# Moving the second fill's row gathers from the plain embedding table to the joined table, with the matching changes to gather order, pacing and linear-term bookkeeping

A Trainium2 kernel in raw Bass, reviewed for correctness before it was run.

## The reference

~~~python
import numpy as np
import jax
import jax.numpy as jnp
def _softmax(x, axis=-1):
    return jax.nn.softmax(x, axis=axis)
def _gelu(x):
    return jax.nn.gelu(x, approximate=True)
def _silu(x):
    return jax.nn.silu(x)
def _sigmoid(x):
    return jax.nn.sigmoid(x)
def _layernorm(x, axis=-1, eps=1e-05):
    m = jnp.mean(x, axis=axis, keepdims=True)
    v = jnp.var(x, axis=axis, keepdims=True)
    return (x - m) / jnp.sqrt(v + eps)
def _scatter_add(tgt, idx, src, axis=0):
    return tgt.at[idx].add(src)
def _segment_sum(src, seg, n):
    return jax.ops.segment_sum(src, seg, n)
kernel_name = 'mk_rec_standalone_d1_rec_r8_4e0ca1'
def setup_inputs(seed: int=0):
    np.random.seed(seed)
    _w = jnp.asarray
    def _rec_inputs():
        import jax
        import jax.numpy as jnp
        _rk = jax.random.key(seed)
        r_x = jnp.stack([jax.random.randint(jax.random.fold_in(jax.random.fold_in(_rk, 1), 0), (2048,), 72, 99964, jnp.int32), jax.random.randint(jax.random.fold_in(jax.random.fold_in(_rk, 1), 1), (2048,), 78, 99917, jnp.int32), jax.random.randint(jax.random.fold_in(jax.random.fold_in(_rk, 1), 2), (2048,), 131, 99898, jnp.int32), jax.random.randint(jax.random.fold_in(jax.random.fold_in(_rk, 1), 3), (2048,), 78, 99862, jnp.int32), jax.random.randint(jax.random.fold_in(jax.random.fold_in(_rk, 1), 4), (2048,), 17, 99945, jnp.int32), jax.random.randint(jax.random.fold_in(jax.random.fold_in(_rk, 1), 5), (2048,), 152, 99949, jnp.int32), jax.random.randint(jax.random.fold_in(jax.random.fold_in(_rk, 1), 6), (2048,), 81, 99775, jnp.int32), jax.random.randint(jax.random.fold_in(jax.random.fold_in(_rk, 1), 7), (2048,), 79, 99885, jnp.int32), jax.random.randint(jax.random.fold_in(jax.random.fold_in(_rk, 1), 8), (2048,), 71, 99987, jnp.int32), jax.random.randint(jax.random.fold_in(jax.random.fold_in(_rk, 1), 9), (2048,), 29, 99954, jnp.int32), jax.random.randint(jax.random.fold_in(jax.random.fold_in(_rk, 1), 10), (2048,), 28, 99945, jnp.int32), jax.random.randint(jax.random.fold_in(jax.random.fold_in(_rk, 1), 11), (2048,), 55, 99939, jnp.int32), jax.random.randint(jax.random.fold_in(jax.random.fold_in(_rk, 1), 12), (2048,), 18, 99907, jnp.int32), jax.random.randint(jax.random.fold_in(jax.random.fold_in(_rk, 1), 13), (2048,), 3, 99946, jnp.int32), jax.random.randint(jax.random.fold_in(jax.random.fold_in(_rk, 1), 14), (2048,), 6, 99946, jnp.int32), jax.random.randint(jax.random.fold_in(jax.random.fold_in(_rk, 1), 15), (2048,), 190, 99935, jnp.int32), jax.random.randint(jax.random.fold_in(jax.random.fold_in(_rk, 1), 16), (2048,), 96, 99865, jnp.int32), jax.random.randint(jax.random.fold_in(jax.random.fold_in(_rk, 1), 17), (2048,), 20, 99964, jnp.int32), jax.random.randint(jax.random.fold_in(jax.random.fold_in(_rk, 1), 18), (2048,), 45, 99917, jnp.int32), jax.random.randint(jax.random.fold_in(jax.random.fold_in(_rk, 1), 19), (2048,), 32, 99942, jnp.int32), jax.random.randint(jax.random.fold_in(jax.random.fold_in(_rk, 1), 20), (2048,), 1, 99938, jnp.int32), jax.random.randint(jax.random.fold_in(jax.random.fold_in(_rk, 1), 21), (2048,), 5, 99978, jnp.int32), jax.random.randint(jax.random.fold_in(jax.random.fold_in(_rk, 1), 22), (2048,), 1, 12483, jnp.int32), jax.random.randint(jax.random.fold_in(jax.random.fold_in(_rk, 1), 23), (2048,), 131, 99973, jnp.int32), jax.random.randint(jax.random.fold_in(jax.random.fold_in(_rk, 1), 24), (2048,), 46, 99986, jnp.int32), jax.random.randint(jax.random.fold_in(jax.random.fold_in(_rk, 1), 25), (2048,), 11, 12488, jnp.int32), jax.random.randint(jax.random.fold_in(jax.random.fold_in(_rk, 1), 26), (2048,), 22, 99973, jnp.int32), jax.random.randint(jax.random.fold_in(jax.random.fold_in(_rk, 1), 27), (2048,), 33, 99714, jnp.int32), jax.random.randint(jax.random.fold_in(jax.random.fold_in(_rk, 1), 28), (2048,), 39, 99987, jnp.int32), jax.random.randint(jax.random.fold_in(jax.random.fold_in(_rk, 1), 29), (2048,), 97, 99990, jnp.int32), jax.random.randint(jax.random.fold_in(jax.random.fold_in(_rk, 1), 30), (2048,), 15, 99971, jnp.int32), jax.random.randint(jax.random.fold_in(jax.random.fold_in(_rk, 1), 31), (2048,), 14, 99990, jnp.int32)], axis=0)
        return r_x
    r_x = _rec_inputs()
    def _L0_rec_setup():
        import jax, jax.numpy as jnp
        import numpy as np
        F = 32
        B = 256
        K = 64
        H = 64
        VOCAB = 12500
        key = jax.random.key(seed)
        ks = jax.random.split(key, 7)
        x = jax.random.randint(ks[0], (F, B), 0, VOCAB)
        emb_v = jax.random.normal(ks[1], (VOCAB, K), jnp.float32) * 0.05
        at_w = jax.random.normal(ks[2], (K, H), jnp.float32) * 0.1
        at_b = jnp.zeros((H,), jnp.float32)
        at_h = jax.random.normal(ks[3], (H, 1), jnp.float32) * 0.1
        p = jax.random.normal(ks[4], (K, 1), jnp.float32) * 0.1
        w0 = jnp.zeros((), jnp.float32)
        w1 = jax.random.normal(ks[5], (VOCAB, 1), jnp.float32) * 0.05
        return {'x': x, 'emb_v': emb_v, 'at_w': at_w, 'at_b': at_b, 'at_h': at_h, 'p': p, 'w0': w0, 'w1': w1}
    _L0_rec_all = _L0_rec_setup()
    _L0_rec_in = {k: v for k, v in _L0_rec_all.items() if k in ('emb_v', 'at_w', 'at_b', 'at_h', 'p', 'w0', 'w1')}
    del _L0_rec_all
    return {'r_x': r_x, 'L0_rec_emb_v': _L0_rec_in['emb_v'], 'L0_rec_at_w': _L0_rec_in['at_w'], 'L0_rec_at_b': _L0_rec_in['at_b'], 'L0_rec_at_h': _L0_rec_in['at_h'], 'L0_rec_p': _L0_rec_in['p'], 'L0_rec_w0': _L0_rec_in['w0'], 'L0_rec_w1': _L0_rec_in['w1']}
def reference(r_x, L0_rec_emb_v, L0_rec_at_w, L0_rec_at_b, L0_rec_at_h, L0_rec_p, L0_rec_w0, L0_rec_w1):
    import jax
    import jax.numpy as jnp
    def _L0_rec_ref(x, emb_v, at_w, at_b, at_h, p, w0, w1):
        import jax, jax.numpy as jnp
        import numpy as np
        F = 32
        B = 256
        K = 64
        H = 64
        VOCAB = 12500
        V = emb_v[x]
        iu, ju = np.triu_indices(F, k=1)
        VV = V[iu] * V[ju]
        hid = jax.nn.relu(jnp.einsum('pbk,kh->pbh', VV, at_w) + at_b)
        score = jnp.einsum('pbh,ho->pbo', hid, at_h)
        pooled = jnp.sum(VV * score, axis=0)
        at_fm_score = pooled @ p
        fm1 = w0 + jnp.sum(w1[x], axis=0)
        logit = at_fm_score + fm1
        prob = jax.nn.sigmoid(logit)
        return prob
    y = _L0_rec_ref(r_x, L0_rec_emb_v, L0_rec_at_w, L0_rec_at_b, L0_rec_at_h, L0_rec_p, L0_rec_w0, L0_rec_w1)
    return y
_drawn_inputs = setup_inputs
def setup_inputs(seed=0):
    import zlib
    import numpy as np
    out = dict(_drawn_inputs(seed))
    spreads = {'L0_rec_at_b': (0.0, 0.8)}
    factors = {'L0_rec_emb_v': 5.784,
     'L0_rec_at_w': 8.0,
     'L0_rec_at_h': 8.0,
     'L0_rec_p': 7.795,
     'L0_rec_w1': 7.883}
    for name, (base, spread) in spreads.items():
        noise = np.random.default_rng([zlib.crc32(name.encode()), seed]).standard_normal(out[name].shape)
        drawn = base * np.exp(spread * noise) if base else spread * noise
        out[name] = jnp.asarray(drawn.astype(out[name].dtype))
    for name, factor in factors.items():
        out[name] = (out[name] * factor).astype(out[name].dtype)
    return out
~~~

## The kernel before

This version passed the check below.

~~~python
import itertools
from contextlib import ExitStack
import concourse.bass as bass
from concourse import mybir
FIELDS, BATCH, EMB, HID, VOCAB = 32, 2048, 64, 64, 12500
QUARTERS = 4
NB = BATCH // QUARTERS
NM = NB // QUARTERS
FILL_M = 4
FILLS = NM // FILL_M
GROUP = FILL_M * QUARTERS
TILES = 2 * FILL_M
GATHERS = 2 * TILES
STEPS = FIELDS // 4
ROUNDS = 2 * STEPS
PAIRS = FIELDS - 1
COLS = GROUP * PAIRS
BANK = GROUP * FIELDS
V_ROW, X_ROW = FIELDS + 1, PAIRS + 2
ORDER = [(s, g) for s in range(STEPS) for g in range(2)]
FIRST_ORDER = [(s, g) for g in range(2) for s in range(STEPS // 2)] + ORDER[ROUNDS // 2:]
TURN_BEFORE, LATE_TURN = 6, 12
LATE_FILLS = (1, 2)
LOOP_BEFORE = 2
SCORED_AFTER = {5: (-1, (6, 7)), 11: (0, (0, 1, 2)), 15: (0, (3, 4, 5))}
LAST_STEPS = (6, 7)
X_SLOTS, H_SLOTS, Z_SLOTS = 4, 8, 3
RAW_SLOT = 4
HALF_FIELDS = FIELDS // 2
ROW = EMB + 1
EMB_AT, W1_AT = (1, 0), (0, EMB)
JOINT = EMB + 2
RUN = VOCAB // 128 // 4 * 4
PIECES = 4
PIECE = RUN // PIECES
MAIN = 128 * RUN
TAIL_RUN = 53
PLAIN_FILLS = 2
TAIL = (VOCAB - MAIN) // TAIL_RUN
COPIES = 2
GROUP_AFTER = (0, 3, 7, 10)
LANES, HELD_FILLS = 4, 2
def segments(s):
    low = 2 * s
    return [(low, low + 1, low + 1, PAIRS - low), (HALF_FIELDS + low, HALF_FIELDS - 1, 0, low + 1)]
def run_of(tile, offset, dims):
    return bass.AP(tile.tensor, offset, [list(tile.ap[0])] + dims)
def turn_before(t):
    return LATE_TURN if isinstance(t, int) and t in LATE_FILLS else TURN_BEFORE
def z_slot(t, r):
    return (r if r < turn_before(t) else r + 1) % Z_SLOTS
TURN_SLOT = TURN_BEFORE % Z_SLOTS
def z_before(t, r):
    if r == 2:
        return -3
    if r < 2:
        return r - 2
    return r - 2 if turn_before(t) <= r < turn_before(t) + 2 else r - 3
def afm_kernel(nc, r_x, emb_v, at_w, at_b, at_h, p, w0, w1, out):
    fp32, bf16 = mybir.dt.float32, mybir.dt.bfloat16
    int32, uint32 = mybir.dt.int32, mybir.dt.uint32
    ALU = mybir.AluOpType
    ACT = mybir.ActivationFunctionType
    AX = mybir.AxisListType
    table = nc.dram_tensor("table", (COPIES * VOCAB, JOINT), fp32, kind="Internal").ap()
    ctx = ExitStack()
    with ctx:
        def sb(name, shape, dt=fp32):
            return ctx.enter_context(nc.sbuf_tensor(name, shape, dt))
        def ps(name, shape):
            return ctx.enter_context(nc.psum_tensor(name, shape, fp32))
        def sem(name):
            return ctx.enter_context(nc.semaphore(name))
        w_sb = sb("w_sb", [128, HID])
        vectors = sb("vectors", [3, 128])
        columns = sb("columns", [128, 3])
        bias, pcol, hcol = [columns[:, n:n + 1] for n in range(3)]
        pmask = sb("pmask", [128, 2])
        w0_sb = sb("w0_sb", [QUARTERS, 1])
        ident = sb("ident", [128, 128])
        score_w = sb("score_w", [128, STEPS, FIELDS])
        zeros = sb("zeros", [128, BANK], bf16)
        upper = sb("upper", [128, FIELDS])
        jrow_i = sb("jrow_i", [128, FIELDS], int32)
        prow_i = sb("prow_i", [128, 1], int32)
        step_i = sb("step_i", [128, STEPS, FIELDS // STEPS, STEPS], int32)
        own_step = sb("own_step", [128, STEPS, FIELDS])
        bits_i = sb("bits_i", [128, 4], int32)
        row_i = sb("row_i", [128, 1])
        row_q = sb("row_q", [128, 1])
        first_half = sb("first_half", [128, 1])
        upper_first = sb("upper_first", [128, FIELDS])
        lower_last = sb("lower_last", [128, HALF_FIELDS])
        pick_Q = sb("pick_Q", [128, QUARTERS])
        pick = sb("pick", [128, 2 * QUARTERS - 1])
        idx_raw = sb("idx_raw", [128, NB], int32)
        idx = sb("idx", [128, NB], uint32)
        joint_idx = sb("joint_idx", [128, NB], uint32)
        odd_row = sb("odd_row", [128, 1], int32)
        copy_at = sb("copy_at", [128, 1])
        raw_w1 = sb("raw_w1", [128, RUN])
        joined = sb("joined", [128, RUN, JOINT])
        tail = sb("tail", [TAIL, TAIL_RUN, JOINT])
        tail_w1 = sb("tail_w1", [TAIL, TAIL_RUN])
        rows = [sb(f"rows{i}", [128, TILES, 2, ROW]) for i in range(2)]
        V_tile = [sb(f"V{i}", [128, 2 * GROUP, V_ROW]) for i in range(2)]
        V = [v[:, :, 0:FIELDS] for v in V_tile]
        pV = sb("pV", [128, 2 * GROUP, 2, 2, FIELDS // 2])
        X = sb("X", [128, X_SLOTS, 2, 2 * GROUP, X_ROW])
        H = sb("H", [128, H_SLOTS, 2, 2 * COLS])
        raw = H[:, RAW_SLOT:H_SLOTS, :, :].rearrange("p s h c -> p (s h c)")[:, 0:RUN * EMB].rearrange("p (r e) -> p r e", e=EMB)
        gram = [sb(f"gram{i}", [128, GROUP, FIELDS]) for i in range(2)]
        gram_last = sb("gram_last", [128, GROUP, HALF_FIELDS])
        prod = sb("prod", [128, GROUP, FIELDS])
        idx_wrap, idx_sum = [z[:, :, :].rearrange("p b j -> p (b j)") for z in (gram[0], prod)]
        part = sb("part", [128, FILLS * GROUP])
        w1_all = sb("w1_all", [128, QUARTERS, NM])
        y_sb = sb("y_sb", [QUARTERS, QUARTERS, NM])
        warm = sb("warm", [QUARTERS, 1])
        Z = ps("Z", [128, Z_SLOTS, 2, BANK])
        SG = [ps(f"SG{i}", [128, GROUP, FIELDS]) for i in range(2)]
        logit = Z[0:QUARTERS, 0:2, :, 0:NM].rearrange("a s h m -> a (s h) m")
        idx_loaded = sem("idx_loaded")
        idx_chain = sem("idx_chain")
        idx_ready = sem("idx_ready")
        w1_loaded = sem("w1_loaded")
        raw_loaded = [sem(f"raw_loaded{k}") for k in range(PIECES)]
        rows_joined = [sem(f"rows_joined{k}") for k in range(PIECES)]
        tail_loaded = sem("tail_loaded")
        w1_joined = sem("w1_joined")
        table_stored = sem("table_stored")
        copy_chain = sem("copy_chain")
        spread_ready = sem("spread_ready")
        w_loaded = sem("w_loaded")
        vectors_loaded = sem("vectors_loaded")
        columns_ready = sem("columns_ready")
        columns_kept = sem("columns_kept")
        w0_loaded = sem("w0_loaded")
        zeros_ready = sem("zeros_ready")
        iotas_ready = sem("iotas_ready")
        mask_chain = sem("mask_chain")
        consts_ready = sem("consts_ready")
        pmask_ready = sem("pmask_ready")
        score_w_cleared = sem("score_w_cleared")
        ident_cleared = sem("ident_cleared")
        ident_ready = sem("ident_ready")
        w1_first = sem("w1_first")
        rows_landed = [sem(f"rows_landed{lane}") for lane in range(LANES)]
        first_turned = sem("first_turned")
        first_v = sem("first_v")
        rows_gathered = [sem(f"rows_gathered{i}") for i in range(2)]
        rows_turned = sem("rows_turned")
        w1_kept = sem("w1_kept")
        v_ready = sem("v_ready")
        pv_ready = sem("pv_ready")
        x_ready = sem("x_ready")
        z_ready = sem("z_ready")
        hid_ready = sem("hid_ready")
        scored = sem("scored")
        gram_ready = sem("gram_ready")
        gram_halves = sem("gram_halves")
        gram_masked = sem("gram_masked")
        prod_ready = sem("prod_ready")
        part_ready = sem("part_ready")
        sigmoid_loaded = sem("sigmoid_loaded")
        logit_ready = sem("logit_ready")
        y_ready = sem("y_ready")
        y_stored = sem("y_stored")
        block = ctx.enter_context(nc.Block())
        def over_fills(eng, fill):
            fill(0, 0, True, False)
            fill(1, 1, False, False)
            fill(2, 0, False, False)
            with eng.Fori(3, FILLS - 2, 2) as t:
                fill(t, 1, False, False)
                fill(t + 1, 0, False, False)
            fill(FILLS - 1, (FILLS - 1) % 2, False, True)
        def gathered(t, parity):
            return 16 * GATHERS // 2 * (t - parity - HELD_FILLS + 2)
        def landed(gathers):
            return 16 * gathers // LANES
        def piece(dram, k):
            return dram[0:MAIN, :].rearrange("(p r) k -> p r k", p=128)[:, k * PIECE:(k + 1) * PIECE, :]
        def last_rows(dram):
            return dram[MAIN:VOCAB, :].rearrange("(p r) k -> p r k", r=TAIL_RUN)
        def load_idx(eng, q):
            eng.dma_start(idx_raw[q * FIELDS:(q + 1) * FIELDS, :], r_x[:, q * NB:(q + 1) * NB]).then_inc(idx_loaded, 16)
        def load_piece(eng, k):
            eng.dma_start(raw[:, k * PIECE:(k + 1) * PIECE, :], piece(emb_v, k)).then_inc(raw_loaded[k], 16)
        def copy(n):
            return table[n * VOCAB:(n + 1) * VOCAB, :]
        def store_piece(eng, n, k):
            eng.dma_start(piece(copy(n), k), joined[:, k * PIECE:(k + 1) * PIECE, :]).then_inc(table_stored, 16)
        def store_tail(eng, n):
            eng.dma_start(last_rows(copy(n)), tail[:, :, :]).then_inc(table_stored, 16)
        @block.sync
        def _(sp):
            for q in range(QUARTERS // 2):
                load_idx(sp, q)
            for k in range(PIECES):
                load_piece(sp, k)
            sp.dma_start(tail[:, :, 1:1 + EMB], last_rows(emb_v)).then_inc(tail_loaded, 16)
            sp.dma_start(w0_sb[:, :], w0.to_broadcast([QUARTERS, 1])).then_inc(w0_loaded, 16)
            sp.wait_ge(w1_joined, 4)
            for k in range(PIECES):
                sp.wait_ge(rows_joined[k], 1)
                for n in range(COPIES):
                    store_piece(sp, n, k)
            sp.wait_ge(tail_loaded, 16)
            for n in range(COPIES):
                store_tail(sp, n)
            sp.wait_ge(y_ready, 1)
            sp.dma_start(out.rearrange("(q a m) o -> a q (m o)", q=QUARTERS, a=QUARTERS), y_sb[:, :, :]).then_inc(y_stored, 16)
            sp.wait_ge(y_stored, 16)
        @block.gpsimd
        def _(pool):
            nc.gpsimd.iota(prow_i[:, :], pattern=[[0, 1]], base=0, channel_multiplier=1)
            nc.gpsimd.iota(step_i[:, :, :, :], pattern=[[1, STEPS], [0, FIELDS // STEPS], [-1, STEPS]], base=0,
                           channel_multiplier=0)
            nc.gpsimd.iota(jrow_i[:, :], pattern=[[1, FIELDS]], base=0, channel_multiplier=0).then_inc(iotas_ready, 1)
            nc.gpsimd.memset(ident[:, :], 0.0).then_inc(ident_cleared, 1)
            pool.wait_ge(ident_cleared, 1)
            nc.gpsimd.affine_select(out=ident[:, :], in_=ident[:, :], compare_op=ALU.not_equal, fill=1.0, base=0,
                                    pattern=[[-1, 128]], channel_multiplier=1).then_inc(ident_ready, 1)
            flat = table.rearrange("v (k o) -> (v k) o", o=1)
            def gather(t, paced=False):
                joint, held = t >= PLAIN_FILLS, t < HELD_FILLS
                source, at_rows = (flat, joint_idx) if joint else (emb_v, idx)
                for g in range(2):
                    for m in range(FILL_M):
                        if paced and g == 0 and m == 0:
                            pool.wait_ge(gram_ready, t - 1)
                        elif paced and m % 2 == 0:
                            pool.wait_ge(z_ready, ROUNDS * (t - 2) + GROUP_AFTER[2 * g + m // 2])
                        for half in range(2):
                            n = GATHERS * t + 2 * (FILL_M * g + m) + half
                            if held and n >= LANES:
                                pool.wait_ge(rows_landed[n % LANES], 16 * (n // LANES))
                            col = (2 * half + g) * NM + t * FILL_M + m
                            c0, c1 = (0, ROW) if joint else (EMB_AT[half], EMB_AT[half] + EMB)
                            arrived = rows_landed[n % LANES] if held else rows_gathered[t % 2]
                            pool.indirect_dma_start(out=rows[t % 2][:, g * FILL_M + m, half, c0:c1], out_offset=None,
                                                    in_=source,
                                                    in_offset=bass.IndirectOffsetOnAxis(ap=at_rows[:, col:col + 1], axis=0)
                                                    ).then_inc(arrived, 16)
            plain_w1 = [(Q, n) for n in range(PLAIN_FILLS * FILL_M) for Q in range(QUARTERS)]
            def gather_w1(Q, n):
                at = bass.IndirectOffsetOnAxis(ap=idx[:, Q * NM + n:Q * NM + n + 1], axis=0)
                pool.indirect_dma_start(out=w1_all[:, Q, n:n + 1], out_offset=None, in_=w1, in_offset=at
                                        ).then_inc(w1_first, 16)
            pool.wait_ge(idx_ready, 1)
            gather(0)
            pool.wait_ge(idx_ready, 2)
            gather(1)
            pool.wait_ge(spread_ready, 1)
            pool.wait_ge(table_stored, 16 * COPIES * (PIECES + 1))
            pool.wait_ge(first_turned, 2)
            gather(2)
            for t in range(3, FILLS):
                pool.wait_ge(rows_turned, t - 2)
                if t - 2 >= PLAIN_FILLS:
                    pool.wait_ge(w1_kept, 2 * (t - 1 - PLAIN_FILLS))
                gather(t, paced=True)
            for Q, n in plain_w1:
                gather_w1(Q, n)
        @block.vector
        def _(dve):
            nc.vector.memset(zeros[:, :], 0.0).then_inc(zeros_ready, 1)
            for tile in V_tile:
                nc.vector.memset(tile[:, :, FIELDS:V_ROW], 0.0)
            dve.wait_ge(idx_loaded, 16 * QUARTERS)
            for k, (m0, m1) in enumerate(((0, FILL_M), (FILL_M, NM))):
                raws, wrap, total, ok = [z[:, :].rearrange("p (a m) -> p a m", a=QUARTERS)[:, :, m0:m1]
                                         for z in (idx_raw, idx_wrap, idx_sum, idx)]
                nc.vector.tensor_scalar(wrap, raws, 0.0, float(VOCAB), ALU.is_lt, ALU.mult).then_inc(idx_chain, 1)
                dve.wait_ge(idx_chain, 2 * k + 1)
                nc.vector.tensor_tensor(total, raws, wrap, ALU.add).then_inc(idx_chain, 1)
                dve.wait_ge(idx_chain, 2 * k + 2)
                nc.vector.tensor_scalar(ok, total, 0.0, float(VOCAB - 1), ALU.max, ALU.min).then_inc(idx_ready, 1)
            dve.wait_ge(idx_ready, 2)
            for half in range(2):
                cols = slice(half * 2 * NM, (half + 1) * 2 * NM)
                nc.vector.tensor_scalar(joint_idx[:, cols], idx[:, cols], float(JOINT), float(half), ALU.mult, ALU.add
                                        ).then_inc(idx_ready, 1)
            dve.wait_ge(columns_ready, 1)
            nc.vector.tensor_copy(columns[:, :], Z[:, 0, 0, 0:3]).then_inc(columns_kept, 1)
            nc.vector.memset(score_w[:, :, :], 0.0).then_inc(score_w_cleared, 1)
            nc.vector.memset(pick[:, :], 0.0).then_inc(mask_chain, 1)
            dve.wait_ge(iotas_ready, 1)
            dve.wait_ge(mask_chain, 1)
            nc.vector.memset(pick[:, QUARTERS - 1:QUARTERS], 1.0)
            nc.vector.tensor_scalar(bits_i[:, 0:1], prow_i[:, :], 15, 1, ALU.bitwise_and, ALU.logical_shift_left)
            nc.vector.tensor_scalar(bits_i[:, 1:2], prow_i[:, :], 4, 1, ALU.logical_shift_right, ALU.bitwise_and)
            nc.vector.tensor_scalar(bits_i[:, 2:3], prow_i[:, :], 4, 2, ALU.logical_shift_right, ALU.bitwise_and)
            nc.vector.tensor_scalar(bits_i[:, 3:4], prow_i[:, :], 6, None, ALU.logical_shift_right).then_inc(mask_chain, 1)
            nc.vector.tensor_scalar(odd_row[:, :], prow_i[:, :], 1, None, ALU.bitwise_and).then_inc(copy_chain, 1)
            dve.wait_ge(copy_chain, 1)
            nc.vector.tensor_scalar(copy_at[:, :], odd_row[:, :], float(VOCAB * JOINT), None, ALU.mult).then_inc(copy_chain, 1)
            dve.wait_ge(copy_chain, 2)
            dve.wait_ge(idx_ready, 4)
            spread = joint_idx[:, :].rearrange("p (a m) -> p a m", m=NM)[:, :, PLAIN_FILLS * FILL_M:NM]
            nc.vector.tensor_scalar(spread, spread, copy_at[:, 0:1], None, ALU.add).then_inc(spread_ready, 1)
            dve.wait_ge(mask_chain, 2)
            nc.vector.tensor_tensor(row_i[:, :], bits_i[:, 0:1], bits_i[:, 1:2], ALU.add)
            nc.vector.tensor_tensor(row_q[:, :], bits_i[:, 2:3], bits_i[:, 3:4], ALU.add).then_inc(mask_chain, 1)
            dve.wait_ge(mask_chain, 3)
            nc.vector.tensor_scalar(upper[:, :], jrow_i[:, :], row_i[:, :], None, ALU.is_gt)
            nc.vector.tensor_scalar(first_half[:, :], row_i[:, :], float(HALF_FIELDS), None, ALU.is_lt)
            nc.vector.tensor_scalar(lower_last[:, :], jrow_i[:, HALF_FIELDS:FIELDS], row_i[:, :], None, ALU.is_lt)
            nc.vector.tensor_scalar(own_step[:, :, :], step_i[:, :, :, :].rearrange("p s a e -> p s (a e)"), 0.0, None,
                                    ALU.is_equal)
            nc.vector.tensor_scalar(pick_Q[:, :], jrow_i[:, 0:QUARTERS], row_q[:, :], None, ALU.is_equal).then_inc(mask_chain, 1)
            nc.vector.memset(pmask[:, :], 0.0).then_inc(mask_chain, 1)
            dve.wait_ge(mask_chain, 4)
            nc.vector.tensor_scalar(upper_first[:, :], upper[:, :], first_half[:, :], None, ALU.mult).then_inc(mask_chain, 1)
            def loaded_consts():
                dve.wait_ge(mask_chain, 6)
                dve.wait_ge(columns_kept, 1)
                for half in range(2):
                    rng = slice(64 * half, 64 * half + 64)
                    last = nc.vector.tensor_copy(pmask[rng, half:half + 1], pcol[rng, :])
                last.then_inc(pmask_ready, 1)
                dve.wait_ge(score_w_cleared, 1)
                for half in range(2):
                    rng = slice(64 * half, 64 * half + 64)
                    own = slice(HALF_FIELDS * half, HALF_FIELDS * half + HALF_FIELDS)
                    last = nc.vector.tensor_scalar(score_w[rng, :, own], own_step[rng, :, own], hcol[rng, 0:1], None, ALU.mult)
                last.then_inc(consts_ready, 1)
            def first_keep_v(g):
                dve.wait_ge(first_turned, g + 1)
                nc.vector.tensor_copy(V[0][:, g * GROUP:(g + 1) * GROUP, :], SG[1][:, :, :]).then_inc(first_v, 1)
            def mask_gram(t, parity):
                dve.wait_ge(gram_ready, t + 1)
                last = HALF_FIELDS - 1
                nc.vector.tensor_tensor(gram_last[:, :, 0:last], SG[parity][:, :, HALF_FIELDS:FIELDS - 1],
                                        lower_last[:, 0:last].unsqueeze(1).to_broadcast([128, GROUP, last]), ALU.mult)
                nc.vector.tensor_tensor(gram[parity][:, :, 0:PAIRS], SG[parity][:, :, 1:FIELDS],
                                        upper_first[:, 1:FIELDS].unsqueeze(1).to_broadcast([128, GROUP, PAIRS]), ALU.mult
                                        ).then_inc(gram_halves, 1)
                dve.wait_ge(gram_halves, t + 1)
                nc.vector.tensor_tensor(gram[parity][:, :, 0:last], gram[parity][:, :, 0:last],
                                        gram_last[:, :, 0:last], ALU.add).then_inc(gram_masked, 1)
            def weigh(t, parity):
                dve.wait_ge(gram_masked, t + 1)
                dve.wait_ge(scored, STEPS * (t + 1))
                nc.vector.tensor_tensor(prod[:, :, 0:PAIRS], SG[parity][:, :, 0:PAIRS], gram[parity][:, :, 0:PAIRS],
                                        ALU.mult).then_inc(prod_ready, 1)
            def sum_pairs(t):
                dve.wait_ge(prod_ready, t + 1)
                nc.vector.tensor_reduce(part[:, bass.ds(t * GROUP, GROUP)], prod[:, :, 0:PAIRS], AX.X, ALU.add
                                        ).then_inc(part_ready, 1)
            def products(t, parity, first, last):
                if not first:
                    dve.wait_ge(v_ready, t)
                for r, (s, g) in enumerate(FIRST_ORDER if first else ORDER):
                    if first and r in (0, STEPS // 2):
                        first_keep_v(g)
                        dve.wait_ge(first_v, g + 1)
                    if first and r == 2:
                        loaded_consts()
                    if r == 8:
                        mask_gram(t, parity)
                    if r == 10 and not first:
                        weigh(t - 1, 1 - parity)
                    if r == 12 and not first:
                        sum_pairs(t - 1)
                    if not first:
                        dve.wait_ge(z_ready, ROUNDS * t + r - 2 * X_SLOTS + 1)
                    elif s >= X_SLOTS:
                        dve.wait_ge(z_ready, FIRST_ORDER.index((s - X_SLOTS, g)) + 1)
                    x0, v0 = (4 * (s % X_SLOTS) + g) * GROUP * X_ROW, g * GROUP * V_ROW
                    for i, j, at, n in segments(s):
                        vj = run_of(V_tile[parity][:, :, :], v0 + j, [[1, 2], [V_ROW, GROUP], [1, n]])
                        vi = run_of(V_tile[parity][:, :, :], v0 + i, [[1, 2], [V_ROW, GROUP], [0, n]])
                        xo = run_of(X[:, :, :, :, :], x0 + at, [[2 * GROUP * X_ROW + 1, 2], [X_ROW, GROUP], [1, n]])
                        last_one = nc.vector.tensor_tensor(xo, vj, vi, ALU.mult)
                    last_one.then_inc(x_ready, 1)
            over_fills(dve, products)
            weigh(FILLS - 1, (FILLS - 1) % 2)
            sum_pairs(FILLS - 1)
        @block.scalar
        def _(act):
            def keep_v(t, parity):
                act.wait_ge(rows_turned, t)
                if not (isinstance(t, int) and t == 1):
                    act.wait_ge(x_ready, ROUNDS * (t - 1))
                    act.wait_ge(gram_ready, t - 1)
                nc.scalar.copy(V[parity][:, :, :], Z[:, TURN_SLOT, :, :].rearrange("p g (b f) -> p (g b) f", f=FIELDS)
                               ).then_inc(v_ready, 1)
            def keep_pv(t, parity, half):
                if isinstance(t, int) and t == 0:
                    act.wait_ge(first_v, 2)
                    act.wait_ge(pmask_ready, 1)
                else:
                    act.wait_ge(v_ready, t)
                    act.wait_ge(gram_ready, t)
                nc.scalar.activation(pV[:, :, half, :, :], V[parity][:, :, :].rearrange("p b (i c) -> p b c i", c=2),
                                     ACT.Copy, scale=pmask[:, half:half + 1]).then_inc(pv_ready, 1)
            def keep_w1(t, parity):
                for half in range(2):
                    src = rows[parity][:, :, half, W1_AT[half]].rearrange("p (g m) -> p g m", g=2)
                    nc.scalar.copy(w1_all[:, 2 * half:2 * half + 2, bass.ds(t * FILL_M, FILL_M)], src
                                   ).then_inc(w1_kept, 1)
            for q in range(QUARTERS // 2, QUARTERS):
                load_idx(nc.scalar, q)
            nc.scalar.dma_start(raw_w1[:, :], w1[0:MAIN, :].rearrange("(p r) o -> p (r o)", p=128)).then_inc(w1_loaded, 16)
            nc.scalar.dma_start(tail_w1[:, :], w1[MAIN:VOCAB, :].rearrange("(p r) o -> p (r o)", r=TAIL_RUN)).then_inc(w1_loaded, 16)
            for n, vector in enumerate((at_b.rearrange("(o h) -> o h", o=1), p.rearrange("h o -> o h"), at_h.rearrange("h o -> o h"))):
                for half in range(2):
                    nc.scalar.dma_start(vectors[n:n + 1, half * 64:half * 64 + 64], vector).then_inc(vectors_loaded, 16)
            for half in range(2):
                nc.scalar.dma_start(w_sb[half * 64:half * 64 + 64, :], at_w).then_inc(w_loaded, 16)
            act.wait_ge(ident_ready, 1)
            nc.scalar.activation(warm[:, :], ident[0:QUARTERS, 0:1], ACT.Sigmoid).then_inc(sigmoid_loaded, 1)
            act.wait_ge(w1_loaded, 32)
            for c in (0, 1 + EMB):
                nc.scalar.copy(joined[:, :, c], raw_w1[:, :]).then_inc(w1_joined, 1)
                nc.scalar.copy(tail[:, :, c], tail_w1[:, :]).then_inc(w1_joined, 1)
            for k in range(PIECES):
                act.wait_ge(raw_loaded[k], 16)
                r0, r1 = k * PIECE, (k + 1) * PIECE
                nc.scalar.copy(joined[:, r0:r1, 1:1 + EMB], raw[:, r0:r1, :]).then_inc(rows_joined[k], 1)
            act.wait_ge(columns_kept, 1)
            def relus(t, parity, first, last):
                for r in range(ROUNDS):
                    if not last and not first:
                        late = turn_before(t) == LATE_TURN
                        if r == turn_before(t):
                            keep_v(t + 1, 1 - parity)
                        if r == (14 if late else 12):
                            keep_pv(t + 1, 1 - parity, 0)
                            keep_w1(t + 1, 1 - parity)
                        if r == (15 if late else 14):
                            keep_pv(t + 1, 1 - parity, 1)
                    if first and r == STEPS // 2:
                        for half in range(2):
                            keep_pv(0, 0, half)
                    act.wait_ge(z_ready, ROUNDS * t + r + 1)
                    s, g = (FIRST_ORDER if first else ORDER)[r]
                    if g == 0 and (not first or s >= H_SLOTS):
                        act.wait_ge(scored, STEPS * t + s - H_SLOTS + 1)
                    nc.scalar.activation(H[:, s % H_SLOTS, :, COLS * g:COLS * g + COLS], Z[:, z_slot(t, r), :, 0:COLS], ACT.Relu,
                                         bias=bias).then_inc(hid_ready, 1)
                if first:
                    keep_v(1, 1)
                    for half in range(2):
                        keep_pv(1, 1, half)
            over_fills(act, relus)
            act.wait_ge(w0_loaded, 16)
            act.wait_ge(logit_ready, 1)
            nc.scalar.activation(y_sb[:, :, :], logit,
                                 ACT.Sigmoid, bias=w0_sb[:, 0:1]).then_inc(y_ready, 1)
        @block.tensor
        def _(pe):
            def turn(t, parity):
                if isinstance(t, int) and t < HELD_FILLS:
                    for lane in range(LANES):
                        pe.wait_ge(rows_landed[lane], landed(GATHERS * (t + 1)))
                    pe.nop(nofuse=True)
                else:
                    pe.wait_ge(rows_gathered[parity], gathered(t, parity))
                embs = rows[parity][:, :, :, :].rearrange("p t h k -> p t (h k)")
                for g in range(2):
                    for m in range(FILL_M):
                        last = nc.tensor.transpose(Z[:, TURN_SLOT, g, 128 * m:128 * m + 128],
                                                   embs[:, g * FILL_M + m, 1:1 + 2 * EMB], ident[:, :])
                last.then_inc(rows_turned, 1)
            def first_turn(g):
                for lane in range(LANES):
                    pe.wait_ge(rows_landed[lane], landed(GATHERS // 2 * (g + 1)))
                pe.nop(nofuse=True)
                if g == 1:
                    pe.wait_ge(first_v, 1)
                embs = rows[0][:, :, :, :].rearrange("p t h k -> p t (h k)")
                banked = SG[1][:, :, :].rearrange("p b f -> p (b f)")
                for m in range(FILL_M):
                    last = nc.tensor.transpose(banked[:, 128 * m:128 * m + 128],
                                               embs[:, g * FILL_M + m, 1:1 + 2 * EMB], ident[:, :])
                last.then_inc(first_turned, 1)
            def keep_busy(n):
                for _ in range(n):
                    nc.tensor.matmul(SG[0][0:32, :, :], zeros[:, 0:32], zeros[:, :].rearrange("p (b j) -> p b j", j=FIELDS),
                                     start=True, stop=True)
            def hidden(t, r, first, last):
                pe.wait_ge(x_ready, ROUNDS * t + r + 1)
                if r == turn_before(t) + 2 and not first and not last:
                    pe.wait_ge(v_ready, t + 1)
                elif not first or r >= Z_SLOTS:
                    pe.wait_ge(hid_ready, ROUNDS * t + z_before(t, r) + 1)
                pe.nop(nofuse=True)
                s, g = (FIRST_ORDER if first else ORDER)[r]
                for half in range(2):
                    k = slice(64 * half, 64 * half + 64)
                    for par in range(2):
                        done = nc.tensor.matmul(Z[64 * par:64 * par + 64, z_slot(t, r), half, 0:COLS], w_sb[k, :],
                                                X[k, s % X_SLOTS, par, GROUP * g:GROUP * g + GROUP, 1:FIELDS],
                                                start=True, stop=True)
                done.then_inc(z_ready, 1)
            def scores(t, parity, s):
                order = FIRST_ORDER if isinstance(t, int) and t == 0 else ORDER
                pe.wait_ge(hid_ready, ROUNDS * t + order.index((s, 1)) + 1)
                if s == 0:
                    if isinstance(t, int) and t == 0:
                        pe.wait_ge(consts_ready, 1)
                    pe.wait_ge(gram_masked, t + 1)
                for g in range(2):
                    for half in range(2):
                        at = 32 * (2 * g + half)
                        hid = H[:, s % H_SLOTS, half, g * COLS:(g + 1) * COLS]
                        last = nc.tensor.matmul(SG[parity][at:at + 32, :, 0:PAIRS], score_w[:, s, :],
                                                hid.rearrange("p (b j) -> p b j", j=PAIRS),
                                                start=(s == 0), stop=(s == STEPS - 1), skip_group_check=True)
                last.then_inc(scored, 1)
            def grams(t, parity):
                pe.wait_ge(pv_ready, 2 * t + 2)
                if not (isinstance(t, int) and t <= 1):
                    pe.wait_ge(prod_ready, t - 1)
                for b in range(GROUP):
                    for g in range(2):
                        for half in range(2):
                            at = 32 * (2 * g + half)
                            last = nc.tensor.matmul(SG[parity][at:at + 32, b, :],
                                                    pV[:, g * GROUP + b, half, :, :].rearrange("p c i -> p (c i)"),
                                                    V[parity][:, g * GROUP + b, :], start=(b == 0), stop=(b == GROUP - 1),
                                                    skip_group_check=True)
                last.then_inc(gram_ready, 1)
            pe.wait_ge(ident_ready, 1)
            pe.wait_ge(vectors_loaded, 16 * 6)
            nc.tensor.transpose(Z[:, 0, 0, 0:3], vectors[:, :], ident[0:3, 0:3]).then_inc(columns_ready, 1)
            first_turn(0)
            pe.wait_ge(zeros_ready, 1)
            keep_busy(6)
            pe.wait_ge(w_loaded, 32)
            pe.wait_ge(columns_kept, 1)
            def products(t, parity, first, last, rounds=range(ROUNDS)):
                for r in rounds:
                    if r == turn_before(t) and not first and not last:
                        pe.wait_ge(hid_ready, ROUNDS * t + turn_before(t) - Z_SLOTS + 1)
                        turn(t + 1, 1 - parity)
                    hidden(t, r, first, last)
                    if first and r == 3:
                        first_turn(1)
                    if isinstance(t, int) and t <= 1 and r == 5:
                        grams(t, parity)
                    if first and r == ROUNDS - 1:
                        pe.wait_ge(hid_ready, ROUNDS - 1)
                        turn(1, 1)
                    if r in SCORED_AFTER:
                        back, steps = SCORED_AFTER[r]
                        for s in steps:
                            if back == 0:
                                scores(t, parity, s)
                            elif not first:
                                scores(t - 1, 1 - parity, s)
                    if r == ROUNDS - 1 and not first and not last:
                        grams(t + 1, 1 - parity)
            def linear_term():
                pe.wait_ge(w1_first, 16 * QUARTERS * PLAIN_FILLS * FILL_M)
                pe.wait_ge(w1_kept, 2 * (FILLS - PLAIN_FILLS))
                pe.wait_ge(hid_ready, ROUNDS * FILLS)
                for Q in range(QUARTERS):
                    for q in range(QUARTERS):
                        rng = slice(32 * q, 32 * q + 32)
                        nc.tensor.matmul(logit[:, q, :], pick[rng, QUARTERS - 1 - Q:2 * QUARTERS - 1 - Q],
                                         w1_all[rng, Q, :], start=(Q == 0), stop=False,
                                         tile_position=(32 * q, 0), skip_group_check=True)
            head, rest = range(LOOP_BEFORE), range(LOOP_BEFORE, ROUNDS)
            products(0, 0, True, False)
            products(1, 1, False, False)
            products(2, 0, False, False)
            products(3, 1, False, False, head)
            with pe.Fori(3, FILLS - 2, 2) as t:
                products(t, 1, False, False, rest)
                products(t + 1, 0, False, False)
                products(t + 2, 1, False, False, head)
            products(FILLS - 1, (FILLS - 1) % 2, False, True, rest)
            for s in LAST_STEPS:
                scores(FILLS - 1, (FILLS - 1) % 2, s)
            linear_term()
            by_q = part[:, :].rearrange("p (m q) -> p q m", q=QUARTERS)
            for done, m0, m1 in ((FILLS - 1, 0, NM - FILL_M), (FILLS, NM - FILL_M, NM)):
                pe.wait_ge(part_ready, done)
                for q in range(QUARTERS):
                    last = nc.tensor.matmul(logit[:, q, m0:m1], pick_Q[:, :], by_q[:, q, m0:m1],
                                            start=False, stop=True, skip_group_check=True)
            last.then_inc(logit_ready, 1)
_INS = ["r_x", "L0_rec_emb_v", "L0_rec_at_w", "L0_rec_at_b", "L0_rec_at_h", "L0_rec_p", "L0_rec_w0", "L0_rec_w1"]
def kernel(**inputs):
    import numpy as _np
    import concourse.bacc as _bacc
    from concourse import mybir as _mybir
    from concourse.bass_utils import run_bass_kernel_spmd as _run
    nc = _bacc.Bacc("TRN2", target_bir_lowering=False, num_devices=1)
    arrays, args = {}, []
    for name in _INS:
        a = _np.ascontiguousarray(inputs[name])
        if a.ndim == 0:
            a = a.reshape(1, 1)
        arrays[f"in_{name}_dram"] = a
        args.append(nc.dram_tensor(f"in_{name}_dram", a.shape, _mybir.dt.from_np(a.dtype), kind="ExternalInput").ap())
    out = nc.dram_tensor("out_dram", (BATCH, 1), _mybir.dt.float32, kind="ExternalOutput").ap()
    afm_kernel(nc, *args, out)
    r = _run(nc, [arrays], core_ids=[0])
    return r.results[0]["out_dram"]
~~~

## The change

The change leaves only fill 0 on the plain `emb_v` path. Fill 1 now reads the joined DRAM table, so each of its gathers also brings the `w1` value of its row. This removes 16 of the 32 small `gather_w1` transfers at the tail, and `keep_w1(1, 1)` copies fill 1's values out of `rows[1]` instead. Fill 1 starts once the table is stored, and its gathers are issued back to back without the per-lane hold.

~~~diff
--- before.py
+++ after.py
@@ -34,9 +34,9 @@
 PIECES = 4
 PIECE = RUN // PIECES
 MAIN = 128 * RUN
 TAIL_RUN = 53
-PLAIN_FILLS = 2
+PLAIN_FILLS = 1
 TAIL = (VOCAB - MAIN) // TAIL_RUN
 COPIES = 2
 GROUP_AFTER = (0, 3, 7, 10)
 LANES, HELD_FILLS = 4, 2
@@ -233,9 +233,9 @@
                         elif paced and m % 2 == 0:
                             pool.wait_ge(z_ready, ROUNDS * (t - 2) + GROUP_AFTER[2 * g + m // 2])
                         for half in range(2):
                             n = GATHERS * t + 2 * (FILL_M * g + m) + half
-                            if held and n >= LANES:
+                            if not joint and n >= LANES:
                                 pool.wait_ge(rows_landed[n % LANES], 16 * (n // LANES))
                             col = (2 * half + g) * NM + t * FILL_M + m
                             c0, c1 = (0, ROW) if joint else (EMB_AT[half], EMB_AT[half] + EMB)
                             arrived = rows_landed[n % LANES] if held else rows_gathered[t % 2]
@@ -249,12 +249,11 @@
                 pool.indirect_dma_start(out=w1_all[:, Q, n:n + 1], out_offset=None, in_=w1, in_offset=at
                                         ).then_inc(w1_first, 16)
             pool.wait_ge(idx_ready, 1)
             gather(0)
-            pool.wait_ge(idx_ready, 2)
-            gather(1)
             pool.wait_ge(spread_ready, 1)
             pool.wait_ge(table_stored, 16 * COPIES * (PIECES + 1))
+            gather(1)
             pool.wait_ge(first_turned, 2)
             gather(2)
             for t in range(3, FILLS):
                 pool.wait_ge(rows_turned, t - 2)
@@ -444,8 +443,9 @@
                 if first:
                     keep_v(1, 1)
                     for half in range(2):
                         keep_pv(1, 1, half)
+                    keep_w1(1, 1)
             over_fills(act, relus)
             act.wait_ge(w0_loaded, 16)
             act.wait_ge(logit_ready, 1)
             nc.scalar.activation(y_sb[:, :, :], logit,
~~~

## The check

The check is the build for the chip, then a run in the instruction-level simulator with its race detector on. The run must end, and the outputs must be finite and agree with the reference within bounds. The ways it can end:

A. it passes
B. a data race: two accesses to the same memory (SBUF, PSUM or DRAM) that nothing orders, a PSUM bank conflict among them
C. a semaphore race: a wait that different increments can meet, or an increment or clear that is not ordered with a wait and can change what the wait sees
D. deadlock or hang: instructions wait on each other for ever, whether the build finds the cycle, the simulator stops, or the run times out
E. NaN or inf turns up in an output or on the way
F. wrong values: finite, but they differ from the reference by more than the check allows
G. a read of memory that was never written or still holds another tile's data, or an access out of bounds
H. the build refuses the kernel: no space, an operand or instruction that the hardware rules do not allow, or a check of the builder such as low-precision accumulation
I. the chip stops the program with an error

## The review, before the run

**Row indices and table contents.** `gather(1)` now reads `joint_idx` columns 4 to 7 of each quarter. `spread` starts at `PLAIN_FILLS * FILL_M` = 4, so those columns get the copy offset. `pool.wait_ge(spread_ready, 1)` covers the index arithmetic, because DVE waits for `idx_ready` 4 before it. The dropped `idx_ready` 2 wait is therefore not needed. `gather_w1` reads `idx` columns 0 to 3, which `idx_ready` 1 covers. The largest offset is about 1.65 million, exact in fp32.

**Table.** There are ten stores of 16, so `16 * COPIES * (PIECES + 1)` = 160 is the exact total. It is waited for before `gather(1)`. Safe.

**Layout.** Joint gathers write columns 0:65 of both halves of `rows[1]`. The transpose reads 1:129 and `keep_w1` reads columns 0 and 64. All of these are written.

**`w1_kept` and `w1_first`.** Fills 1 to 31 give 62 increments, and `linear_term` waits for `2 * (FILLS - PLAIN_FILLS)` = 62. `gather(3)` waits for `2 * (3 - 1 - 1)` = 2, which is `keep_w1(1, 1)` finished with `rows[1]`. `gather(4)` waits for 4. `w1_first` gets 16 gathers of 16 = 256, which matches. `keep_w1(1, 1)` follows `keep_v(1, 1)`, whose `rows_turned` wait orders it after the landing.

**Deadlock.** Table storage needs only SP, early ACT work, input loads and Pool's `ident_ready`, which comes before the gathers. Nothing there waits for fill 1. `gather(2)` needs `first_turned` 2, which needs only fill 0. No cycle.

**`rows_landed`, the least trusted place.** Both held fills still increment the same four lanes: `arrived = rows_landed[n % LANES] if held else ...`, with `HELD_FILLS` still 2. Only the guard changed, to `if not joint and n >= LANES`.

Take lane 0. Fill 0 posts gathers 0, 4, 8 and 12. Gather 12 is issued after the lane reaches 48, and nothing on Pool then waits for it to land. Fill 1 posts gathers 16, 20, 24 and 28 to the same lane.

PE's `first_turn(1)` waits for `landed(16)` = 64 and then transposes rows that gather 12 writes. Before the change, gather 16 waited for the lane to reach 64, so only gathers 0, 4, 8 and 12 could meet that wait. Now gather 16 follows only `spread_ready` and `table_stored`. Neither chain includes the landing of gathers 12 to 15 or PE's wait:
- `spread_ready` comes from DVE before `first_keep_v`.
- `table_stored` comes through SP and ACT before the relus.
- The `first_turned` 2 wait still stands after `gather(1)`.

So 48 plus increments from gather 16 can reach 64 while gather 12 is partly in flight. The other three lanes are the same.

Sharing the Pool queue is no substitute for the missing wait. The Trainium skill, "DMA: Bandwidth & Descriptors", says the engines finish independently, and that two transfers in flight on one semaphore can satisfy the earlier one's threshold too soon. In practice the table build probably takes long enough for fill 0 to land first, so values would likely be right. A race detector judges ordering, not likely timing.

`first_turn(0)` at 32 is still sound, since gather 8 waits for 32. `turn(1)` at 128 is the full total and also sound. Later fills use `rows_gathered`, where each parity's next fill follows the turn that consumed the previous one.

The remaining hope is a detector that treats one Pool queue's gathers as completing in issue order. The four lanes and their holds suggest that such order was not accepted. If the fault were reported through the bytes, it would be a race on `rows[0]` between gathers 12 to 15 and PE. The semaphore itself is the more direct complaint.

**Numerics, shapes and space.** Arithmetic is unchanged and no allocation grows.

Chances: A 14%, B 8%, C 71%, D 2%, E 1%, F 2%, G 1%, H 1%, I 0%.

Forecast: C

## The result

The version failed with a semaphore race.

~~~text
SemaphoreRace: PE (I-2875) waits for semaphore $131 rows_landed0 >= 64, which can be met by Pool (I-121) (incremented it to 48), Pool (I-137) (incremented it to 64) and also by Pool (I-121) (incremented it to 48), Pool (I-190) (incremented it to 128): on hardware the wait may pass after either.
~~~

## The repair

A later version passed the same check. Against the failing version:

~~~diff
--- before.py
+++ after.py
@@ -39,7 +39,7 @@
 TAIL = (VOCAB - MAIN) // TAIL_RUN
 COPIES = 2
 GROUP_AFTER = (0, 3, 7, 10)
-LANES, HELD_FILLS = 4, 2
+LANES, HELD_FILLS = 4, 1
 def segments(s):
     low = 2 * s
     return [(low, low + 1, low + 1, PAIRS - low), (HALF_FIELDS + low, HALF_FIELDS - 1, 0, low + 1)]
@@ -176,7 +176,7 @@
                 fill(t + 1, 0, False, False)
             fill(FILLS - 1, (FILLS - 1) % 2, False, True)
         def gathered(t, parity):
-            return 16 * GATHERS // 2 * (t - parity - HELD_FILLS + 2)
+            return 16 * GATHERS // 2 * (t - (1 if parity else 2) + 2)
         def landed(gathers):
             return 16 * gathers // LANES
         def piece(dram, k):
@@ -234,7 +234,7 @@
                             pool.wait_ge(z_ready, ROUNDS * (t - 2) + GROUP_AFTER[2 * g + m // 2])
                         for half in range(2):
                             n = GATHERS * t + 2 * (FILL_M * g + m) + half
-                            if not joint and n >= LANES:
+                            if held and n >= LANES:
                                 pool.wait_ge(rows_landed[n % LANES], 16 * (n // LANES))
                             col = (2 * half + g) * NM + t * FILL_M + m
                             c0, c1 = (0, ROW) if joint else (EMB_AT[half], EMB_AT[half] + EMB)
~~~

## Which parts matter

Each of these was run through the same check:

- only the part of the repair at lines 42 to 42 (from `LANES, HELD_FILLS = 4, 2`) of the failing version: failed with a semaphore race ("SemaphoreRace: PE (I-3050) waits for semaphore $138 rows_gathered1 >= 128, which can be met by Pool (I-154) (incremented it to 16), Pool (I-157) (incremented it to 32), Pool (I-160) (incremented it to 48), Pool (I-163) (incremented it to 64), Pool (I-166) (incremented it to 80), Pool (I-169) (incremented it to 96), Pool (I-172) (incremented it to 112), Pool (I-175) (incremented it to 128) and also by Pool (I-178) (incremented it to 144), Pool (I-181) (incremented it to 160), Pool (I-184) (incremented it to 176), Pool (I-187) (incremented it to 192), Pool")
- only the part of the repair at lines 179 to 179 (from `return 16 * GATHERS // 2 * (t - parity - HELD_FILLS + 2)`) of the failing version: failed with a semaphore race, as before
- only the part of the repair at lines 237 to 237 (from `if not joint and n >= LANES:`) of the failing version: passed the check

## Why

**The fault.** These parts of the failing version together cause it:
- `if not joint and n >= LANES:` removes the per-lane hold from fill 1.
- `arrived = rows_landed[n % LANES] if held else rows_gathered[t % 2]`, with `LANES, HELD_FILLS = 4, 2`, still sends fill 1's completions to the lanes of fill 0.
- `pe.wait_ge(rows_landed[lane], landed(GATHERS // 2 * (g + 1)))` in `first_turn` counts fill 0's gathers on those lanes.

**The arithmetic.** `GATHERS` is 16. `landed(16)` is 16 * 16 / 4 = 64, so `rows_landed0 >= 64` is the lane 0 wait of `first_turn(1)`. No other wait on that lane uses 64 in this version.

Lane 0 receives gathers 0, 4, 8 and 12 from fill 0, and 16, 20, 24 and 28 from fill 1. In issue order they raise the lane to 16, 32, 48, 64, then 80, 96, 112, 128. The tool's "incremented it to 48" is therefore gather 8, "to 64" is gather 12, and "to 128" is gather 28.

Gather 12 is issued after Pool sees 48. Nothing on Pool then waits for it to land. Fill 1 waits only for `spread_ready` and `table_stored`, and neither chain includes that landing or PE's wait. `pool.wait_ge(first_turned, 2)` comes only after `gather(1)`.

So 48 plus 16 from any fill 1 gather on the lane also makes 64, with gather 12 still in flight. Before the change, gather 16 waited for the lane to reach 64, so only fill 0 could meet the wait.

**The repair.** The runs show that line 237 alone is enough. `if held and n >= LANES:` with `HELD_FILLS` at 2 holds fill 1 again, so gather 16 waits for 64. That is a real ordering: no fill 1 increment on a lane can exist before fill 0's four have landed. Its cost is that fill 1 no longer runs unheld.

The full repair cures the fault another way. With `LANES, HELD_FILLS = 4, 1`, fill 1 posts to `rows_gathered[1]`, so the lanes count fill 0 only. Line 237 then changes nothing, since `held` and `not joint` both mean `t < 1`. Lines 42 and 179 without line 237 should therefore give the same program; that pair was not run.

Line 42 needs line 179. With the old formula and `HELD_FILLS` 1, `gathered(1, 1)` is 128 * (1 - 1 - 1 + 2) = 128, half of fill 1's 256. That is the `rows_gathered1 >= 128` race of the first partial run. The same formula asks 384 for fill 2, while `rows_gathered[0]` gets 256 before `gather(4)`, and `gather(4)` needs that turn. This would hang if the race were not reported first (not seen in a run).

Line 179 gives 256 for fills 1 and 2, and 512 for fills 3 and 4, which matches. Alone it does not touch the lanes, and the run failed as before. With `HELD_FILLS` 2 it would also ask 512 for fill 3, when `rows_gathered[1]` holds 256 (not seen, since that run ended in the race).

**Not settled.** The message names gather 28; why the tool chose it over 16, 20 or 24 is not shown. No run shows wrong values or the actual timing.

## On a chip

It could do harm: PE could pass the wait and transpose part of `rows[0]` before gathers 12 to 15 have landed, which gives wrong embeddings with no error. The Trainium skill, "DMA: Bandwidth & Descriptors", reports stale reads on trn2 when two in-flight DMAs share a semaphore and the later one's engine completions fill the earlier one's count. How likely it is here is not shown, since the table build between the two fills may usually give fill 0 time to land.

## The review in hindsight

The review was right. The deciding step was noticing that only the guard had changed: "Both held fills still increment the same four lanes". It then worked lane 0 through: 48 after three gathers, gather 12 unheld after issue, gather 16 free to add, and PE waiting for 64. The tool reported exactly that wait, with the totals 48 and 64.

It also closed the two alternative orderings by tracing `spread_ready` and `table_stored` back to their producers and finding neither behind gather 12. It placed the `first_turned` wait after `gather(1)`.

It used gather 16 as the intruder, and the tool named the increment to 128, which is gather 28. The same argument covers both, so this is not a flaw. Its doubt about a detector that accepts the Pool queue's issue order was settled against that idea by the run.

## What to carry to other kernels

When a hold or pacing wait is removed from a DMA, check which semaphore that DMA still increments and which earlier waits count on it. A threshold for earlier transfers is sound only if later transfers on the same semaphore cannot start until it is reached, or if they post elsewhere. If they are moved to another semaphore, recompute every threshold derived from the boundary: here `HELD_FILLS` changed alone led to a new race on `rows_gathered1`.
